# A change to a kernel

A Trainium2 kernel in raw Bass. Each change is traced through the code before it is run; then its result is given, and at the end why.

## The inputs

From the reference program:

~~~python
kernel_name = 'mk_vit_tower_cls_d1_tok_img1024_r4_669928'
~~~

The reference program's inputs, by name, type and shape:

~~~text
x: float32 [32, 256, 256, 1]
cls_tok: float32 [1, 1, 256]
L0_tok_Wa: float32 [1024, 1]
L0_tok_ba: float32 [1]
L0_tok_Wd1: float32 [3072, 3]
L0_tok_bd1: float32 [3]
L0_tok_Wd2: float32 [12288, 3]
L0_tok_bd2: float32 [3]
L0_tok_Wd3: float32 [49152, 3]
L0_tok_bd3: float32 [3]
L0_attn_R: float32 [256, 256]
L0_ffn_gate_w: float32 [8, 256]
L0_ffn_ln_gamma: float32 [256]
L0_ffn_ln_beta: float32 [256]
L0_ffn_fc1s: float32 [8, 1024, 256]
L0_ffn_b1s: float32 [8, 1024]
L0_ffn_fc2s: float32 [8, 256, 1024]
L0_ffn_b2s: float32 [8, 256]
~~~

## The kernel

This version passes the check below. Parts that the changes do not touch are left out, as marked.

~~~python
from contextlib import ExitStack
import concourse.bass as bass
from concourse import mybir
ALU = mybir.AluOpType
ACT = mybir.ActivationFunctionType
AX_X = mybir.AxisListType.X
F32 = mybir.dt.float32
F32R = mybir.dt.float32r
BF16 = mybir.dt.bfloat16
F16 = mybir.dt.float16
I32 = mybir.dt.int32
P = 128
NB = 32
HB = 16
NH = 2
D = 256
NT = 257
NE = 8
NF = 1024
KTOK = NB * NT // NE
NJ = 10
# ... lines 22 to 27 stand in the diff
EPS = 1e-5
MASKED = -1.0e9
PARTS = ((0, 0), (0, 1), (1, 0))
ROUNDS = 12
# ... lines 32 to 34 left out
for _name, _n in [("ident", P), ("same", P), ("before", P), ("causal", P),
                  ("sign", 3), ("slot", 9), ("batch", 1), ("diag", CG), ("pick", NJ), ("fold", P), ("mixed", 4 * CG), ("blocks", P),
                  ("owner", 5), ("rep1", P), ("rep2", P), ("rep3", 2 * P), ("levels", 5 * ROUNDS + 3)]:
# ... lines 38 to 40 left out
def build_program(nc, x, cls_tok, Wa, ba, Wd1, bd1, Wd2, bd2, Wd3, bd3, R, gate_w, gate_wT, gamma, beta,
                  fc1T, b1, fc2T, b2, b2T, const, out, debug=None):
    ctx = ExitStack()
    with ctx:
        def sb(name, shape, dt=F32):
            return ctx.enter_context(nc.sbuf_tensor(name, shape, dt))
        def sem(name):
            return ctx.enter_context(nc.semaphore(name))
        rows = nc.dram_tensor("rows", [NB * NT, DG], F32).ap()
        out_rows = out.rearrange("b t d -> (b t) d")
        bank = [ctx.enter_context(nc.psum_tensor(f"bank{i}", [P, 512], F32)) for i in range(8)]
        Zb, Hb, Tb, Rb, Sb, Pb, Ab0, Ab1 = bank
        Ab = [Ab0, Ab1]
# ... lines 54 to 95 left out
        mm2 = sb("mm2", [P, 2])
# ... lines 97 to 124 left out
        def sb(name, shape, dt=F32):
            return phase.enter_context(nc.sbuf_tensor(name, shape, dt))
# ... lines 127 to 130 left out
        def cut(n):
            a[0] += n
            assert a[0] <= 10816, a[0]
            return ARENA[:, a[0] - n:a[0]]
        WP = cut(NH * D * NJ).rearrange("p (h c j) -> p h c j", h=NH, c=D)
        wp_end = a[0]
        bsum = [{lv: cut((D >> lv) * 3) for lv in (1, 2, 3)} for _ in range(NH)]
        band = {lv: cut(3 * (D >> lv) * 3).rearrange("p (k m) -> p k m", k=3) for lv in (1, 2, 3)}
        bandA = cut(32)
        Xc = [cut(NH * D).rearrange("p (h c) -> p h c", h=NH) for _ in range(2)]
        L1 = cut(NH * 128).rearrange("p (h c) -> p h c", h=NH)
        late, a[0] = a[0], wp_end
        I2 = cut(NH * 64).rearrange("p (h c) -> p h c", h=NH)
        I1 = cut(NH * 128).rearrange("p (h c) -> p h c", h=NH)
        OP = [cut(LEAF * P).rearrange("p (g m) -> p g m", g=LEAF) for _ in range(2)]
        Ex = [cut(NH * DG).rearrange("p (h c) -> p h c", h=NH) for _ in range(2)]
        assert a[0] <= late - 2 * NH * D - NH * 128
# ... lines 148 to 154 stand in the diff
        hc = [sb(f"hc{i}", [P, NH, D]) for i in range(4)]
        gwb = sb("gwb", [P, NE, D])
        clsb = sb("clsb", [P, D])
        ET = [sb(f"ET{i}", [P, 2, NT]) for i in range(2)]
        GT = [sb(f"GT{i}", [P, 2, NE + NT]) for i in range(2)]
        H1 = [sb(f"H1{i}", [P, NH, D]) for i in range(4)]
# ... lines 161 to 171 left out
        TUG = sb("TUG", [P, NB, NH, NE])
        TEG = sb("TEG", [P, NB, NH, NE])
# ... lines 174 to 181 left out
        CX = sb("CX", [P, DG])
        ch = sb("ch", [P, DG])
# ... lines 184 to 189 left out
        WH = [[ctx.enter_context(nc.sbuf_tensor(f"w{l}{'hl'[i]}{eh}", [P, k, n], F32R)) for i in range(2)]
              for l, k, n in ((1, 2, NF), (2, 8, D)) for eh in range(2)]
# ... lines 192 to 194 left out
        raw = ctx.enter_context(nc.sbuf_tensor("raw", [P, 2 * NF], F32))
# ... lines 196 to 198 left out
        ob = [ctx.enter_context(nc.sbuf_tensor(f"ob{i}", [P, D], F32)) for i in range(3)]
        yg = [ctx.enter_context(nc.sbuf_tensor(f"yg{i}", [P, 9, DG], F32)) for i in range(2)]
        names = """ld_const ld_x0 ld_x1 ld_x2 ld_x3 ld_par ld_band0 ld_band1 ld_band2 ld_band3 ld_bias ld_cls cvt wp wp_part wp_v rep lg_mm lg_m lg_r z_mm z_c z_e bw_t bw_c w8_mm w8 wide
# ... lines 202 to 208 stand in the diff
            if not isinstance(count, int) or count > 0:
                eng.wait_ge(s[name], count)
        def apart(eng):
            eng.nop(nofuse=True)
# ... lines 213 to 225 left out
        def spread_blocks(ops, m):
            blocks = OB[:, bass.ds(m.n, 1), :].rearrange("p b (g k) -> p (b g) k", k=CG)
# ... lines 228 to 233 left out
        def steps(eng, emit, ahead=1):
# ... lines 235 to 237 left out
            for k in range(HEAD):
                emit(*images(0, k, True))
            with eng.Fori(HEAD // UNROLL, TAIL // UNROLL) as i:
                for k in range(UNROLL):
                    emit(*images(i, k, False))
            for k in range(TAIL, NB + LAG):
                emit(*images(0, k, True))
        class Job:
            def __init__(self, el, k):
                self.k, self.el, self.eh, self.c = k % 6, el + k // 6, k // 3 % 2, k % 3
                self.q, self.j, self.p = self.el * 2 + self.eh, el * 6 + k, k % 2
                self.e = self.q
                self.half, self.group = (self.q // 4, self.q % 4) if isinstance(self.q, int) else (1, self.q - 4)
                self.q_next = not (isinstance(self.q, int) and self.q == NE - 1)
                self.t0, self.t1 = CHUNKS[self.c]
# ... lines 253 to 260 stand in the diff
        OT_AT, OB_AT = (2, 4, 6), (3, 5, 7)
        TURN_AT, HIGH_AT, LOW_AT, BACK_AT = 3, 4, 5, 6
        WHIGH_AT = (1, 3)
        def flat(weights, half):
            return weights[:, :, :].rearrange("p a b -> p (a b)")[:, half * NF:(half + 1) * NF]
        def second(prev, f):
            cut = CUT[3 if prev.c < 2 else 2]
            return [(n // len(TERMS), n % len(TERMS)) for n in range(cut[f - 1] if f else 0, cut[f])]
        def ring(job, f):
            return (job.k * 8 + f) % 3
        def spread(tiles, at, steps_):
            return [tile for i, tile in enumerate(tiles) if (i + 1) * steps_ // (len(tiles) + 1) == at]
        def back_bank(t):
# ... lines 274 to 282 stand in the diff
                last = isinstance(el, int) and el == 3
                emit(Job(el, k - 1) if k or not isinstance(el, int) or el else None, Job(el, k),
                     Job(el, k + 1) if not last or k < 5 else None,
                     [(Job(el, f), t) for f, t in tiles if not last])
            for k in range(6):
                one(0, k)
            with eng.Fori(1, 3) as el:
                for k in range(6):
                    one(el, k)
            for k in range(6):
                one(3, k)
            emit(Job(3, 5), None, None, [])
        block = ctx.enter_context(nc.Block())
        @block.sync
        def _(sp):
# ... lines 298 to 325 left out
            sp.dma_start(cls_rows[:, D:DG], vcls[0:NB, :]).then_inc(s["cls_st"], 16)
            out_img = out.rearrange("b t d -> b (t d)")
            rows_img = rows.rearrange("(b t) d -> b (t d)", b=NB)
            def emit(_t, _nxt, _a, _b, _c, _d, _e, m):
                if m:
                    dst = out_img[bass.ds(m.n, 1), D:].rearrange("b (h p d) -> p (b h) d", h=NH, p=P)
                    sp.wait_ge(s["base"], m.n + 1)
                    sp.dma_start(dst, Bs[m.p][:, :, :]).then_inc(s[f"base_st{m.p}"], 16)
                    dst = rows_img[bass.ds(m.n, 1), DG:].rearrange("b (h p d) -> p (b h) d", h=NH, p=P)[:, :, 0:D]
                    sp.wait_ge(s["yp"], m.n + 1)
                    sp.dma_start(dst, Yp[m.p][:, :, :]).then_inc(s[f"yp_st{m.p}"], 16)
# ... lines 337 to 351 left out
            sp.wait_ge(s["gt_v"], 2)
            for h in range(NH):
                sp.dma_start(vt[:, :, h, :], GL[:, :, h, :]).then_inc(s["vt_st"], 16)
# ... lines 355 to 364 left out
        def _(po):
# ... lines 366 to 372 left out
            def columns(m):
                after(po, "xc", m.n)
                after(po, "z_done", m.n - 1)
                xv = XS[:, :, :, bass.ds(m.n, 1), :].rearrange("p h g b c -> p h g (b c)")
# ... lines 377 to 379 left out
                g.tensor_tensor(dst[:, :, 128:256].rearrange("p h (g c) -> p h g c", c=CG // 2), x0, x1, ALU.subtract)
                po.wait_ge(s["xc_l"], m.n + 1)
                g.tensor_tensor(dst[:, :, 0:64], L1[:, :, 0::2], L1[:, :, 1::2], ALU.add)
                g.tensor_tensor(dst[:, :, 64:128], L1[:, :, 0::2], L1[:, :, 1::2], ALU.subtract).then_inc(s["xc"], 1)
            def operators(m):
# ... lines 385 to 402 stand in the diff
                if m:
                    po.wait_ge(s["st1"], m.n + 1)
                after(po, "base", t.n - LAG - 1)
                apart(po)
                g.tensor_scalar(A6[:, 0:4], st[:, 1:8:2], EPS, None, ALU.add)
                g.tensor_scalar(nm[t.p][:, :], st[:, 0:8:2], -1.0, None, ALU.mult)
                g.tensor_scalar(A6[:, 4:6], st[:, 5:8:2], 1.0 + EPS, EPS * EPS, ALU.mult, ALU.add)\
                    .then_inc(s["var"], 1)
                po.wait_ge(s["var"], t.n + 1)
                g.tensor_tensor(st[:, 8:14], A6[:, :], mhalf[:, :], ALU.pow).then_inc(s["pow"], 1)
                po.wait_ge(s["pow"], t.n + 1)
                apart(po)
                g.tensor_tensor(N6[t.p][:, 0:4], st[:, 8:12], nm[t.p][:, :], ALU.mult)
                g.tensor_tensor(N6[t.p][:, 4:6], st[:, 12:14], nm[t.p][:, 2:4], ALU.mult)
                g.tensor_scalar(O1[t.p][:, :], st[:, 10:12], 1.0, None, ALU.add).then_inc(s["nrm"], 1)
                g.tensor_copy(TST[:, bass.ds(t.n, 1), :].rearrange("p b k -> p (b k)"), st[:, :]).then_inc(s["tab"], 1)
                if not isinstance(t.n, int) or t.n < NB - 1:
                    if isinstance(t.n, int) and t.n == HEAD - 1:
                        po.wait_ge(s["w8"], 2)
                    operators(t.plus(1))
                if nxt:
                    columns(nxt)
                if isinstance(t.n, int) and t.n == 0:
                    po.wait_ge(s["cls_d"], 2)
                    g.tensor_tensor(cpw[:, 2:4], cpw[:, 0:2], mhalf[:, 0:2], ALU.pow).then_inc(s["cls_p"], 1)
                if isinstance(t.n, int) and t.n == 2:
                    for q in range(2, 4):
                        po.wait_ge(s[f"ld_x{q}"], 16)
# ... lines 431 to 435 left out
            operators(Step(0, 0))
            po.wait_ge(s["st_set"], 2)
            steps(po, emit, 2)
# ... lines 439 to 445 stand in the diff
                for half in range(2):
                    po.wait_ge(s[f"wld{half}"], (layer + 1) * 16)
                    g.tensor_copy(flat((w1s, w2s)[layer][0][0], half), raw[:, half * NF:(half + 1) * NF])\
                        .then_inc(s["whi"], 1)
                    low(0, 0, layer, half)
            tok = bass.IndirectOffsetOnAxis
            def gather(job, t):
                eh, m = job.eh, SLOTS[t]
                po.wait_ge(s["ixd"], job.q * 9 + t + 1)
                apart(po)
# ... lines 456 to 458 left out
            def keep_index(job):
                eh = job.eh
# ... lines 461 to 466 stand in the diff
            def scatter(job, t):
                m = SLOTS[t]
# ... lines 469 to 473 left out
                apart(po)
# ... lines 475 to 481 left out
            po.wait_ge(s["vt_st"], 32)
# ... lines 483 to 485 left out
            def emit(prev, cur, nxt, _tiles):
                split = nxt and cur.q_next and cur.c != 1
                far = Job(cur.el, cur.k + 2) if cur and (cur.q_next or cur.c == 0) else None
                if far and isinstance(far.q, int) and far.q == 0:
                    far = None
                tail = prev and prev.c == 2
                for u in range(3):
                    if prev and not tail:
                        scatter(prev, prev.t0 + u)
                    if far:
                        gather(far, far.t0 + u)
                    if split and u:
                        low(1 - cur.eh, cur.q + 1, cur.c // 2, u - 1)
                for u in range(3):
                    if tail:
                        scatter(prev, prev.t0 + u)
                if cur and cur.c == 1 and cur.q_next:
                    keep_index(Job(cur.el, cur.k + 2))
            jobs(po, emit)
        @block.scalar
        def _(act):
# ... lines 507 to 511 left out
            A = nc.scalar
# ... lines 513 to 518 left out
            def mix_exp(i):
                act.wait_ge(s["z_c"], 3 * i + 3)
                A.activation(z2[:, i, 1:NJ], z2[:, i, 1:NJ], ACT.Exp)
                A.activation(z2[:, i, 0:1], zz[:, i, 0:1], ACT.Exp, scale=-1.0).then_inc(s["z_e"], 1)
# ... lines 523 to 528 left out
            def base_rows(m, h):
                if h == 0:
                    after(act, f"base_st{m.p}", m.h * 16)
                half = A.activation(Bs[m.p][:, h, :], H1[m.r][:, h, :], ACT.Identity,
# ... lines 533 to 535 left out
            def emit(t, _nxt, _a, b, c, d, _e, m):
                if isinstance(t.n, int) and t.n == EARLY + 8:
                    act.wait_ge(s["gt_c"], 6)
                    A.activation(GM[:, 0:EARLY, :, :], GL[:, 0:EARLY, :, :], ACT.Tanh).then_inc(s["gt_t"], 1)
                if isinstance(t.n, int) and t.n == 2:
                    act.wait_ge(s["cls_d"], 3)
                    A.activation(cgl[:, :], cgl[:, :], ACT.Tanh).then_inc(s["cls_a"], 1)
                if isinstance(t.n, int) and t.n == 3:
                    act.wait_ge(s["lg_mm"], 2)
                    mix_exp(1)
                if c:
                    after(act, "sm", c.n - 1)
                    act.wait_ge(s["et"], c.n + 1)
                    A.activation(ET[c.p][:, :, 1:NT], Tb[:, :].rearrange("p (c t) -> p c t", c=2), ACT.Copy)\
# ... lines 550 to 562 stand in the diff
                if d:
                    after(act, "av", d.n - 1)
                    act.wait_ge(s["pt"], d.n + 1)
                    A.activation(PTS[d.p][:, :], Pb[:, 0:384], ACT.Copy).then_inc(s["pt_ev"], 1)
                if old:
                    base_rows(old, 1)
                if c:
                    act.wait_ge(s["er"], c.n + 1)
                    A.activation(GT[c.p][:, :, NE + 1:], Rb[:, :].rearrange("p (c t) -> p c t", c=2), ACT.Copy)\
                        .then_inc(s["er_ev"], 1)
                if b:
                    after(act, "av", b.n - 3)
                    act.wait_ge(s["nrm"], t.n + 1)
                    for h in range(NH):
                        last = A.activation(Ex[b.r][:, h, 0:D], hc[b.r][:, h, :], ACT.Identity,
                                            bias=N6[t.p][:, h:h + 1], scale=ST[t.p][:, 8 + h:9 + h])
                    last.then_inc(s["hcE"], 1)
                if m:
                    after(act, f"yp_st{m.p}", m.h * 16)
                    act.wait_ge(s["nrm"], t.n + 1)
                    for h in range(NH):
                        last = A.activation(Yp[m.p][:, h, :], H1[m.r][:, h, :], ACT.Identity,
# ... lines 585 to 593 left out
            A.activation(levelp, cst("levels"), ACT.Copy).then_inc(s["levels"], 1)
            def high(eh, q, layer, half):
                hi = (w1s, w2s)[layer][eh][0]
                act.wait_ge(s[f"wld{half}"], (q * 2 + layer + 1) * 16)
                A.activation(flat(hi, half), raw[:, half * NF:(half + 1) * NF], ACT.Copy).then_inc(s["whi"], 1)
            def high_rows(job):
                after(act, "hmm", (job.j - 1) * 8)
                for d in range(2):
                    act.wait_ge(s["yr"], job.j * 2 + d + 1)
                    A.activation(yT[job.p][0][:, d, 0:job.w], bank[2 + d][:, 0:job.w], ACT.Copy).then_inc(s["yhi"], 1)
            act.wait_ge(s["gt_c"], 12)
            A.activation(GM[:, EARLY:NB, :, :], GL[:, EARLY:NB, :, :], ACT.Tanh).then_inc(s["gt_t"], 1)
            A.activation(gelu0[:, :], GM[:, 0, 0, 0:1], ACT.Gelu_apprx_tanh)
            act.wait_ge(s["v_set"], 1)
# ... lines 608 to 616 left out
            def hidden(cur, f):
# ... lines 618 to 621 left out
                A.activation(h[:, 0:cur.w], h[:, 0:cur.w], ACT.Gelu_apprx_tanh,
                             bias=b1s[:, bass.ds(cur.e, 1), f]).then_inc(s["hact"], 1)
                act.wait_ge(s["hact"], n)
                A.activation(hT[cur.p][0][:, f, 0:cur.w], h[:, 0:cur.w], ACT.Copy).then_inc(s["hhi"], 1)
            def weighed(prev, t):
# ... lines 627 to 635 left out
                A.activation(ob[t % 3][0:m, :], src, ACT.Copy,
                             scale=yg[prev.eh][0:m, t, bass.ds(prev.e + D, 1)]).then_inc(s["omul"], 1)
            def emit(prev, cur, nxt, _tiles):
                for f in SLICES:
                    if cur:
                        hidden(cur, f)
                    if cur and cur.q_next and cur.c != 1 and f in WHIGH_AT:
                        high(1 - cur.eh, cur.q + 1, cur.c // 2, WHIGH_AT.index(f))
                    if nxt and f == HIGH_AT:
                        high_rows(nxt)
                    if prev and prev.c < 2 and f in OB_AT:
                        weighed(prev, prev.t0 + OB_AT.index(f))
                    if prev and prev.c == 2 and f == BACK_AT:
                        for t in range(prev.t0, prev.t1):
                            weighed(prev, t)
# ... lines 651 to 654 left out
        def _(pe):
# ... lines 656 to 729 left out
            def emit(t, _nxt, a, _b, c, d, _e, _m):
# ... lines 731 to 760 left out
                if d:
                    after(pe, "pt_ev", d.n)
                    pe.wait_ge(s["eg_ev"], d.n + 1)
                    pe.wait_ge(s["pexp"], d.n + 1)
                    for q, c0 in enumerate((1, 130, 258)):
                        last = T.transpose(Pb[:, q * P:(q + 1) * P], Pr[d.p][:, c0:c0 + P], ident)
                    last.then_inc(s["pt"], 1)
                if c:
                    keys(c, 1)
                if early and t.n == 3:
# ... lines 771 to 777 stand in the diff
                    T.matmul(Ab[1][:, 0:DG], PTS[d.p][:, 2 * P:3 * P], Ex[d.r][:, 1, :], start=False, stop=True)\
                        .then_inc(s["av"], 1)
                if c:
                    after(pe, "pexp", c.n)
                    pe.wait_ge(s["er_ev"], c.n + 1)
                    for h, (c0, w) in enumerate(((0, W0), (W0, W1))):
                        for j in range(2):
                            T.matmul(Sb[:, c0:c0 + w], ET[c.p][:, j, 1 + h * P:1 + (h + 1) * P], GT[c.p][:, j, 0:w],
                                     start=(j == 0), stop=False)
                        last = T.matmul(Sb[:, c0 + w - P:c0 + w], identb[:, :], causalb[:, :], start=False, stop=True)
# ... lines 788 to 790 left out
            steps(pe, emit)
            pe.wait_ge(s["vsp_t"], 2)
            for h in range(NH):
                for eh in range(2):
                    q = 2 * h + eh
                    last = T.transpose(bank[0][:, q * P:(q + 1) * P],
                                       GV[:, h, eh, :, :].rearrange("p e b -> p (e b)"), ident)
            last.then_inc(s["vsp"], 1)
            for r in range(ROUNDS):
                for eh in range(2):
                    after(pe, f"pass{eh}", r - 1)
                    total = bank[1 + 2 * eh + r % 2]
# ... lines 803 to 806 left out
                    T.matmul(total[:, 0:2], samen[:, :], cna[eh][:, :], start=False, stop=True).then_inc(s[f"thr{eh}"], 1)
            for eh in range(2):
                pe.wait_ge(s[f"pass{eh}"], ROUNDS - 1)
                total = bank[1 + 2 * eh + ROUNDS % 2]
                T.matmul(total[:, 0:2], cst("same"), kcol[:, 2:4], start=True, stop=False)
                pe.wait_ge(s[f"by_v{eh}"], ROUNDS + 1)
                T.matmul(total[:, 0:2], sameh[:, :], cnd[eh][:, :], start=False, stop=True).then_inc(s[f"thr{eh}"], 1)
            for eh in range(2):
                pe.wait_ge(s[f"pass{eh}"], ROUNDS + 1)
            def asked(half, total):
                pe.wait_ge(s["tk_c"], 2 * half + 1)
                T.matmul(total[:, 0:1], cst("same"), cgt[:, half:half + 1], start=True, stop=True)
                T.matmul(total[:, 1:2], cst("before"), tot[:, half:half + 1], start=True, stop=True).then_inc(s["tk_mm"], 1)
            def begun(half, total):
                pe.wait_ge(s["tk_c"], 2 * half + 2)
                T.matmul(total[:, 2:3], cst("before"), tot[:, half:half + 1], start=True, stop=True).then_inc(s["tk_mm"], 1)
            asked(0, bank[2])
            begun(0, bank[2])
            def place(job, t):
                n, m = job.q * 9 + t, SLOTS[t]
                split = isinstance(job.q, int) and job.q == 0
                if t == 0:
# ... lines 829 to 835 stand in the diff
                         stop=True).then_inc(s["smm"], 1)
            def turn(job):
                after(pe, "yt", job.j * 2)
                pe.wait_ge(s[f"gat{job.eh}{job.c}"], 48 * (job.el + 1))
                for d in range(2):
                    for t in range(job.t0, job.t1):
                        m, at = SLOTS[t], (t - job.t0) * P
                        last = T.transpose(bank[2 + d][:, at:at + m], yg[job.eh][0:m, t, d * P:(d + 1) * P],
                                           ident[0:m, 0:m])
                    last.then_inc(s["yt_t"], 1)
            def first(cur, f):
                after(pe, "hlo", cur.j * 8 + f - 2)
                if f == 2 and isinstance(cur.j, int) and cur.j == 0:
                    pe.wait_ge(s["smc"], 9)
                for n, (d, i, k) in enumerate((d, i, k) for d in range(2) for i, k in PARTS):
                    if f == 0 and n % 3 == 0:
                        pe.wait_ge(s["yt"], cur.j * 2 + d + 1)
                    last = T.matmul(Lb[ring(cur, f)][:, 0:cur.w], w1s[cur.eh][i][:, d, f * P:(f + 1) * P],
                                    yT[cur.p][k][:, d, 0:cur.w], start=(n == 0), stop=(n == 5))
# ... lines 855 to 878 left out
            def tail_back(prev):
                pe.wait_ge(s["oev"], prev.q * 2 + 2)
                for d in range(2):
                    for t in range(prev.t0, prev.t1):
                        m, at = SLOTS[t], (t - prev.t0) * P
                        last = T.transpose(back_bank(t)[0:m, d * P:(d + 1) * P], oT[:, d, at:at + m], ident)
                last.then_inc(s["obk"], 1)
            def emit(prev, cur, nxt, tiles):
                if cur:
                    if cur.c == 0:
                        for half in range(2):
                            pe.wait_ge(s[f"wlo{half}"], cur.q * 2 + 1)
                for f in SLICES:
                    if cur:
                        first(cur, f)
                    if prev:
                        if prev.c == 0 and f == 0:
                            for half in range(2):
                                pe.wait_ge(s[f"wlo{half}"], prev.q * 2 + 2)
                        for u, n in second(prev, f):
                            (token_term if prev.c < 2 else tail_term)(prev, u, n)
                        if prev.c == 2 and f == BACK_AT:
                            tail_back(prev)
                    if nxt and f == TURN_AT:
# ... lines 903 to 913 stand in the diff
                if t == 5:
                    turn(Job(0, 0))
            jobs(pe, emit)
        @block.vector
        def _(dve):
# ... lines 919 to 953 left out
            def link(ins):
                k[0] += 1
                ins.then_inc(s["cls_t2"], 1)
                dve.wait_ge(s["cls_t2"], k[0])
# ... lines 958 to 969 left out
            v.tensor_copy(junk[:, 0:1], CX[:, 0:1]).then_inc(s["cls_t"], 1)
# ... lines 971 to 1008 left out
            def mix_in(i):
# ... lines 1010 to 1014 left out
                v.tensor_tensor(three(z2[:, i, 1:NJ]), three(zz[:, i, 1:NJ]),
                                mx3[:, i, :].unsqueeze(2).to_broadcast([HB, 3, 3]), ALU.subtract).then_inc(s["z_c"], 1)
# ... lines 1017 to 1051 left out
            def gate_terms(b0, b1, n):
# ... lines 1053 to 1055 left out
                v.tensor_tensor(GL[:, im, :, :], TUG[:, im, :, :], wide(col(b0, b1, 14, 16), b0, b1), ALU.mult)\
                    .then_inc(s["gt_c"], 1)
                dve.wait_ge(s["gt_c"], n + 1)
                v.tensor_tensor(sd0[:, im, :], sd0[:, im, :], col(b0, b1, 8, 10, 1, 1), ALU.mult).then_inc(s["gt_c"], 1)
# ... lines 1060 to 1062 left out
                dve.wait_ge(s["gt_c"], n + 2)
                v.tensor_tensor(TEG[:, im, :, :], TEG[:, im, :, :], wide(sd0[:, im, :], b0, b1), ALU.mult)\
                    .then_inc(s["gt_c"], 1)
            def gate_sums(b0, b1, n):
                im = slice(b0, b1)
                dve.wait_ge(s["gt_c"], n + 3)
                v.tensor_tensor(GL[:, im, :, :], GL[:, im, :, :], TEG[:, im, :, :], ALU.add).then_inc(s["gt_c"], 1)
                dve.wait_ge(s["gt_c"], n + 4)
                v.tensor_tensor(GL[:, im, :, :], GL[:, im, :, :], GM[:, im, :, :], ALU.add).then_inc(s["gt_c"], 1)
            def gate_scaled(b0, b1, n):
                im = slice(b0, b1)
                dve.wait_ge(s["gt_c"], n + 5)
                v.tensor_tensor(GL[:, im, :, :], GL[:, im, :, :], wide(col(b0, b1, 10, 12), b0, b1), ALU.mult)\
                    .then_inc(s["gt_c"], 1)
            def gate_values(b0, b1, n):
                dve.wait_ge(s["gt_t"], n)
# ... lines 1079 to 1081 left out
                last.then_inc(s["vsp_t"], 1)
            def emit(t, _nxt, a, _b, c, d, _e, _m):
# ... lines 1084 to 1094 left out
                if isinstance(t.n, int) and t.n == EARLY + 6:
                    dve.wait_ge(s["tug"], EARLY)
                    dve.wait_ge(s["teg"], EARLY)
# ... lines 1098 to 1105 left out
                if a:
# ... lines 1107 to 1111 left out
                    v.tensor_tensor(I1[:, :, 1::2], I2[:, :, :], Z[:, :, 64:128], ALU.subtract).then_inc(s["inv"], 1)
                    dve.wait_ge(s["inv"], a.n + 1)
                    v.tensor_tensor(hc[a.r][:, :, 0::2], I1[:, :, :], Z[:, :, 128:256], ALU.add)
                    v.tensor_tensor(hc[a.r][:, :, 1::2], I1[:, :, :], Z[:, :, 128:256], ALU.subtract).then_inc(s["q"], 1)
# ... lines 1116 to 1121 left out
                    apart(dve)
# ... lines 1123 to 1128 left out
                    v.reciprocal(st[:, 14:16], rsm[d.p][:, :]).then_inc(s["rv"], 1)
                if early and t.n == 3:
                    mix_blocks(1)
# ... lines 1132 to 1140 stand in the diff
                    v.tensor_copy(Ex[c.r][:, :, D:DG],
                                  Sb[:, 0:NH * W0].rearrange("p (h e) -> p h e", h=NH)[:, :, 0:NE])\
                        .then_inc(s["eg_ev"], 1)
                    for h, (k0, k1) in enumerate(KEYS):
                        last = v.tensor_reduce(nmx[c.p][:, h:h + 1], Sb[:, k0:k1], AX_X, ALU.max, negate=True)
                    last.then_inc(s["nmax"], 1)
                if d:
                    after(dve, "base", d.n - 3)
# ... lines 1149 to 1155 stand in the diff
                if d:
                    dve.wait_ge(s["h1"], d.n + 1)
# ... lines 1158 to 1163 stand in the diff
                        last = v.bn_aggr(st[:, 4 + 2 * h:6 + 2 * h], bn1[:, h, :])
                    last.then_inc(s["st1"], 1)
                if early and t.n == 0:
# ... lines 1167 to 1171 left out
            steps(dve, emit)
            dve.wait_ge(s["tab"], NB + LAG)
            dve.wait_ge(s["tug"], NB)
            dve.wait_ge(s["teg"], NB)
# ... lines 1176 to 1179 left out
            for h in range(NH):
                v.tensor_scalar(GL[:, :, h, :], GM[:, :, h, :], 1.0, 0.5, ALU.add, ALU.mult).then_inc(s["gt_v"], 1)
            dve.wait_ge(s["vsp"], 1)
            last = v.tensor_copy(V[:, :, 1:NT].rearrange("p a (h t) -> p a h t", h=NH),
                                 bank[0][:, :].rearrange("p (h a t) -> p a h t", h=NH, a=2))
            last.then_inc(s["v_set"], 1)
            dve.wait_ge(s["v_set"], 1)
# ... lines 1187 to 1228 left out
            dve.wait_ge(s["levels"], 1)
# ... lines 1230 to 1239 left out
            def above(half):
                dve.wait_ge(s[f"tf{half}"], 1)
                v.tensor_scalar(ge[:, half, :], V[:, half, :], Tf[:, half:half + 1], None, ALU.is_gt, ALU.add,
                                accum_out=cgt[:, half:half + 1])
                v.tensor_scalar(eq[:, half, :], V[:, half, :], Tf[:, half:half + 1], None, ALU.is_equal, ALU.add,
                                accum_out=tot[:, half:half + 1]).then_inc(s["tk_c"], 1)
# ... lines 1246 to 1257 stand in the diff
            def ranked(half):
                link(v.tensor_tensor_scan(sc[:, half, :], one[:, :], ge[:, half, :], 0.0, ALU.mult, ALU.add))
                v.tensor_copy(tot[:, half:half + 1], sc[:, half, NT - 1:NT]).then_inc(s["tk_c"], 1)
            def slots(half):
                v.tensor_tensor(TB[:, half, 0:NT], sc[:, half, :], ge[:, half, :], ALU.subtract)
                v.tensor_copy(TB[:, half, NT:NT + 1], cst("batch"))
            def slots_of_images(half, total):
                h, n = slice(half, half + 1), slice(NT + 1, NT + 2)
                dve.wait_ge(s["tk_c"], 2 * half + 2)
                dve.wait_ge(s["tk_mm"], 2 * half + 2)
                v.tensor_tensor(fin[:, h], total[:, 2:3], tot[:, h], ALU.add)
                v.tensor_copy(beg[:, h], total[:, 2:3])
                link(v.tensor_copy(TB[:, half, n], total[:, 2:3]))
                link(v.tensor_copy(mm2[:, h], TB[:, half, n]))
                v.tensor_tensor(TB[:, half, NT + 2:NT + 3], beg[:, h], mm2[:, h], ALU.subtract)
                for e in range(2):
                    last = v.tensor_tensor((begM, finM)[e][:, :, half], (beg, fin)[e][:, h].to_broadcast([P, 5]),
                                           cst("owner"), ALU.mult)
                last.then_inc(s["tc"], 1)
# ... lines 1277 to 1283 stand in the diff
            s["ohu"] = sem("slots_begun")
            s["row"] = sem("row_chain")
            def one_hot(job, c0=0, c1=KTOK, begun="ohu", done="ohd"):
                after(dve, "smm", job.q * 9)
                v.tensor_scalar(ohu[:, c0:c1], iot[:, c0:c1], begM[:, bass.ds(job.group, 1), job.half], None, ALU.is_ge)\
                    .then_inc(s[begun], 1)
                dve.wait_ge(s[begun], job.q + 1)
                v.scalar_tensor_tensor(out=oh[:, c0:c1], in0=iot[:, c0:c1], scalar=finM[:, bass.ds(job.group, 1), job.half],
                                       in1=ohu[:, c0:c1], op0=ALU.is_lt, op1=ALU.mult).then_inc(s[done], 1)
            def place(job, t):
                m, n = SLOTS[t], job.q * 9 + t
                if t == 0:
                    if not isinstance(job.q, int) or job.q > 1:
                        for c in range(3):
                            dve.wait_ge(s[f"gat{job.eh}{c}"], 48 * job.el)
# ... lines 1299 to 1301 left out
                v.tensor_scalar(rk[0:m, t:t + 1], cst("slot")[0:m, t:t + 1], B[0:m, NT + 1:NT + 2], B[0:m, NT + 2:NT + 3],
                                ALU.subtract, ALU.subtract)
# ... lines 1304 to 1306 left out
                v.tensor_scalar(jk[0:m, :], B[0:m, 0:NT], rk[0:m, t:t + 1], None, ALU.is_le, ALU.add,
                                accum_out=pos[0:m, t:t + 1]).then_inc(s["smc"], 1)
                dve.wait_ge(s["smc"], n + 1)
                v.tensor_scalar(idx[job.eh][0:m, t:t + 1], pos[0:m, t:t + 1], rowf[0:m, t:t + 1], None, ALU.add)\
                    .then_inc(s["ixd"], 1)
# ... lines 1312 to 1318 left out
            def low_rows(job):
                for d in range(2):
                    dve.wait_ge(s["yhi"], job.j * 2 + d + 1)
                    v.tensor_tensor(yT[job.p][1][:, d, 0:job.w], bank[2 + d][:, 0:job.w],
                                    yT[job.p][0][:, d, 0:job.w], ALU.subtract).then_inc(s["yt"], 1)
            def low_hidden(cur, f):
                dve.wait_ge(s["hhi"], cur.j * 8 + f + 1)
                v.tensor_tensor(hT[cur.p][1][:, f, 0:cur.w], Lb[ring(cur, f)][:, 0:cur.w],
                                hT[cur.p][0][:, f, 0:cur.w], ALU.subtract).then_inc(s["hlo"], 1)
            def with_bias(prev, t):
                m = SLOTS[t]
                if t == 0:
                    dve.wait_ge(s[f"bld{prev.eh}"], (prev.el + 1) * 16)
                dve.wait_ge(s["om"], prev.q * 6 + t + 1)
                if t < 2:
                    after(dve, "omul", prev.q * 9)
                else:
                    dve.wait_ge(s["omul"], prev.q * 9 + t - 1)
                v.tensor_tensor(ot[t % 2][0:m, :], bank[4 + t % 2][0:m, 0:D], b2b[prev.eh][0:m, :], ALU.add)\
                    .then_inc(s["oadd"], 1)
            def tail_bias(prev, d):
                dve.wait_ge(s["omt"], prev.q * 2 + d + 1)
                if d == 0:
                    after(dve, "obk", prev.q)
                apart(dve)
                v.tensor_scalar(oT[:, d, :], bank[4 + d][:, 0:TAIL_W], b2c[:, bass.ds(prev.e, 1), d], None,
# ... lines 1345 to 1377 stand in the diff
            for t in range(3):
                place(Job(0, 0), t)
            one_hot(Job(0, 0), 3 * P, KTOK, "ohu", "ohd")
# ... lines 1381 to 1385 left out
            jobs(dve, emit)
def constants():
# ... lines 1388 to 1436 left out
    levels = [k * 0.25 ** (r + 1) for r in range(ROUNDS) for k in range(4)] + [0.25 ** (r + 1) for r in range(ROUNDS)]
    put("levels", np.tile(np.array(levels + [0.5 ** 25, 0.5 ** 24, 0.5 ** 25]), (P, 1)))
# ... lines 1439 to 1477 left out
~~~

## The check

Each version is built for the chip and then run in the instruction-level simulator with its race detector on. The run must end, and the outputs must be finite and agree with the reference within bounds. A version can fail by a data race, a semaphore race, a deadlock, NaN or inf, wrong values, a read of memory that it has not written, or a refusal by the build. The simulator fills memory that was never written with NaN and refuses most reads of bytes that still belong to an earlier tile.

## Change 1, to the kernel above

~~~diff
--- before.py
+++ after.py
@@ -22,6 +22,7 @@
 CG = 8
 DG = D + NE
 LEAF = 4
+PIECE = 256
 SLOTS = [P] * 8 + [KTOK - 8 * P]
 CHUNKS = [(0, 3), (3, 6), (6, 9)]
 TAIL_W = sum(SLOTS[6:])
@@ -148,7 +149,6 @@
         a[0] = 0
         Ex += [cut(NH * DG).rearrange("p (h c) -> p h c", h=NH) for _ in range(2)]
         PTS = [cut(384) for _ in range(2)]
-        U = [cut(NH * DG).rearrange("p (h c) -> p h c", h=NH) for _ in range(2)]
         assert a[0] <= wp_end
         a[0] = late
         Pr = [cut(388) for _ in range(2)]
@@ -202,7 +202,7 @@
             cls_d cls_p cls_a cls_t et0 et_cls g_cls cls_st cls_g zero
             xc xc_l z_done i4 inv q st0_b st0 var pow nrm st_set hcE et et_ev er er_ev eg_ev sm nmax pexp pt pt_ev av u h1 rv
             st1_b st1 tug teg base yp tab base_st0 base_st1 yp_st0 yp_st1
-            gt_c gt_t gt_v vt_st vsp_t vsp levels v_set thr0 thr1 tc by_v0 by_v1 by_a0 by_a1 pass0 pass1 next0 next1 try0 try1 tlo0 tlo1 tf0 tf1 tk_c tk_mm oh_begun oh_first
+            gt_c gt_t gt_v vt_st vsp_t vsp levels v_set thr0 thr1 tc by_v0 by_v1 by_a0 by_a1 pass0 pass1 next0 next1 try0 try1 tlo0 tlo1 tf0 tf1 tk_c tk_read tk_mm oh_begun oh_first
             ohd smm smc ixc ixd wld0 wld1 bld0 bld1 whi wlo0 wlo1 hhi hlo yhi yr gat00 gat01 gat02 gat10 gat11 gat12 yt_t yt hmm hact om oadd omul omt oev obk scat0 scat1 scat2 idc""".split()
         s = {n: sem(n) for n in names}
         def after(eng, name, count):
@@ -253,8 +253,8 @@
                 self.w = sum(SLOTS[self.t0:self.t1])
         def place_bank(job, t):
             return bank[6 + t % 2] if isinstance(job.q, int) and job.q == 0 else bank[7]
-        def OTHERS(job):
-            return job and isinstance(job.j, int) and job.j == 3
+        def at_job(job, j):
+            return job and isinstance(job.j, int) and job.j == j
         SLICES = range(NF // P)
         CUT = {3: (11, 22, 32, 42, 52, 62, 72, 72), 2: (10, 20, 30, 40, 48, 48, 48, 48)}
         TERMS = [(f, i, k) for f in SLICES for i, k in PARTS]
@@ -274,9 +274,8 @@
             return bank[4 + t % 2][:, 0:D] if t < 8 else bank[4][:, D:2 * D]
         def jobs(eng, emit):
             def one(el, k):
-                if isinstance(el, int) and el == 0 and k < 3:
-                    both = [(3, t) for t in range(9)] + [(6, t) for t in range(9)]
-                    tiles = both[(0, 7, 12)[k]:(7, 12, 18)[k]]
+                if isinstance(el, int) and el == 0:
+                    tiles = [(3 + k // 2 * 3, t) for t in ((0, 1, 2, 3), (4, 5, 6, 7, 8))[k % 2]]
                 else:
                     far = k // 3 * 3 + 6
                     tiles = [(far, t) for t in range(*((0, 0), (0, 4), (4, 9))[k % 3])]
@@ -385,18 +384,8 @@
                 after(po, "z_done", m.n - 1)
                 apart(po)
                 spread_blocks(g, m).then_inc(s["wide"], 1)
-            def emit(t, nxt, _a, b, _c, d, e, m):
+            def emit(t, nxt, _a, b, _c, _d, _e, m):
                 st = ST[t.p]
-                if d:
-                    po.wait_ge(s["eg_ev"], d.n + 1)
-                    apart(po)
-                    g.tensor_copy(TEG[:, bass.ds(d.n, 1), :, :].rearrange("p b h e -> p (b h) e"), Ex[d.r][:, :, D:DG])\
-                        .then_inc(s["teg"], 1)
-                if e:
-                    po.wait_ge(s["u"], e.n + 1)
-                    apart(po)
-                    g.tensor_copy(TUG[:, bass.ds(e.n, 1), :, :].rearrange("p b h e -> p (b h) e"), U[e.p][:, :, D:DG])\
-                        .then_inc(s["tug"], 1)
                 if b:
                     after(po, "hcE", b.n - 1)
                     po.wait_ge(s["st0"], b.n + 1)
@@ -439,7 +428,9 @@
             def low(eh, q, layer, half):
                 hi, lo = (w1s, w2s)[layer][eh]
                 po.wait_ge(s["whi"], (q * 2 + layer) * 2 + half + 1)
-                rest = g.tensor_tensor(flat(lo, half), raw[:, half * NF:(half + 1) * NF], flat(hi, half), ALU.subtract)
+                for c0 in range(0, NF, PIECE):
+                    rest = g.tensor_tensor(flat(lo, half)[:, c0:c0 + PIECE], raw[:, half * NF + c0:half * NF + c0 + PIECE],
+                                           flat(hi, half)[:, c0:c0 + PIECE], ALU.subtract)
                 rest.then_inc(s[f"wlo{half}"], 1)
             po.wait_ge(s["gt_v"], 2)
             for layer in range(2):
@@ -461,6 +452,8 @@
                 if not isinstance(job.q, int) or job.q > 1:
                     for r in range(3):
                         po.wait_ge(s[f"scat{r}"], (job.q - 1) * 48)
+                elif job.q == 1:
+                    po.wait_ge(s["ixd"], 2 * 9)
                 apart(po)
                 g.tensor_copy(sidx[eh][:, 0:8], idx[eh][:, 0:8])
                 g.tensor_copy(sidx[eh][0:SLOTS[8], 8:9], idx[eh][0:SLOTS[8], 8:9]).then_inc(s["idc"], 1)
@@ -550,13 +543,17 @@
                         .then_inc(s["et_ev"], 1)
                 if d:
                     after(act, "pt", d.n - 1)
-                    after(act, "u", d.n - 1)
+                    after(act, "tug", d.n - 1)
                     after(act, "rv", d.n - 1)
                     act.wait_ge(s["nmax"], d.n + 1)
                     A.activation(Pr[d.p][:, 0:129], Sb[:, KEYS[0][0]:KEYS[0][1]], ACT.Exp, bias=nmx[d.p][:, 0:1],
                                  accum_out=rsm[d.p][:, 0:1])
                     A.activation(Pr[d.p][:, 129:386], Sb[:, KEYS[1][0]:KEYS[1][1]], ACT.Exp, bias=nmx[d.p][:, 1:2],
                                  accum_out=rsm[d.p][:, 1:2]).then_inc(s["pexp"], 1)
+                    act.wait_ge(s["eg_ev"], d.n + 1)
+                    apart(act)
+                    A.activation(TEG[:, bass.ds(d.n, 1), :, :].rearrange("p b h e -> p (b h) e"), Ex[d.r][:, :, D:DG],
+                                 ACT.Copy).then_inc(s["teg"], 1)
                 old = t.back(LAG + 1) if not isinstance(t.n, int) or t.n > LAG else None
                 if old:
                     base_rows(old, 0)
@@ -771,7 +768,8 @@
                     mix_spread(1)
                     pe.wait_ge(s["lg_m"], 2)
                 if d:
-                    after(pe, "u", d.n)
+                    after(pe, "h1", d.n)
+                    after(pe, "tug", d.n)
                     pe.wait_ge(s["pt_ev"], d.n + 1)
                     T.matmul(Ab[0][:, 0:DG], PTS[d.p][:, 0:P], Ex[d.r][:, 0, :], start=True, stop=True)
                     T.matmul(Ab[1][:, 0:DG], PTS[d.p][:, P:2 * P], Ex[d.r][:, 0, :], start=True, stop=False)
@@ -829,7 +827,9 @@
                     pe.wait_ge(s["oh_first" if split else "ohd"], job.q + 1)
                 if t == 3 and split:
                     pe.wait_ge(s["ohd"], 1)
-                if t == 0 and isinstance(job.q, int) and job.q == 3:
+                if t == 4 and isinstance(job.q, int) and job.q == 2:
+                    pe.wait_ge(s["tk_read"], 2)
+                if t == 4 and isinstance(job.q, int) and job.q == 3:
                     pe.wait_ge(s["tc"], 2)
                 after(pe, "smc", n - 1 if isinstance(job.q, int) and job.q == 0 else n)
                 T.matmul(place_bank(job, t)[0:m, 0:NT + 3], oh[:, t * P:t * P + m], TB[:, job.half, :], start=True,
@@ -903,11 +903,12 @@
                         turn(nxt)
                     for tile in spread(tiles, f, 8):
                         place(*tile)
-                    if OTHERS(cur):
-                        if f == 1:
-                            asked(1, bank[7])
-                        if f == 5:
-                            begun(1, bank[7])
+                    if at_job(cur, 3) and f == 0:
+                        pe.wait_ge(s["smc"], 2 * 9 + 4)
+                        asked(1, bank[7])
+                    if at_job(cur, 5) and f == 0:
+                        pe.wait_ge(s["smc"], 3 * 9 + 4)
+                        begun(1, bank[7])
             pe.wait_ge(s["tc"], 1)
             for t in range(9):
                 place(Job(0, 0), t)
@@ -1132,9 +1133,9 @@
                 if d:
                     dve.wait_ge(s["av"], d.n + 1)
                     for h in range(NH):
-                        last = v.scalar_tensor_tensor(out=U[d.p][:, h, :], in0=CX[:, :],
+                        last = v.scalar_tensor_tensor(out=Ab[h][:, 0:D], in0=CX[:, 0:D],
                                                       scalar=Pr[d.p][:, 129 * h:129 * h + 1],
-                                                      in1=Ab[h][:, 0:DG], op0=ALU.mult, op1=ALU.add)
+                                                      in1=Ab[h][:, 0:D], op0=ALU.mult, op1=ALU.add)
                     last.then_inc(s["u"], 1)
                 if c:
                     dve.wait_ge(s["sm"], c.n + 1)
@@ -1149,7 +1150,7 @@
                     dve.wait_ge(s["u"], d.n + 1)
                     dve.wait_ge(s["rv"], d.n + 1)
                     for h in range(NH):
-                        last = v.scalar_tensor_tensor(out=H1[d.r][:, h, :], in0=U[d.p][:, h, 0:D],
+                        last = v.scalar_tensor_tensor(out=H1[d.r][:, h, :], in0=Ab[h][:, 0:D],
                                                       scalar=st[:, 14 + h:15 + h], in1=hc[d.r][:, h, :],
                                                       op0=ALU.mult, op1=ALU.add)
                     last.then_inc(s["h1"], 1)
@@ -1158,6 +1159,12 @@
                     for h in range(NH):
                         last = v.bn_stats(bn1[:, h, :], H1[d.r][:, h, :])
                     last.then_inc(s["st1_b"], 1)
+                    apart(dve)
+                    for h in range(NH):
+                        last = v.scalar_tensor_tensor(out=TUG[:, bass.ds(d.n, 1), h, :].rearrange("p b e -> p (b e)"),
+                                                      in0=CX[:, D:DG], scalar=Pr[d.p][:, 129 * h:129 * h + 1],
+                                                      in1=Ab[h][:, D:DG], op0=ALU.mult, op1=ALU.add)
+                    last.then_inc(s["tug"], 1)
                     dve.wait_ge(s["st1_b"], d.n + 1)
                     apart(dve)
                     for h in range(NH):
@@ -1246,12 +1253,15 @@
             def ranked_at(half):
                 dve.wait_ge(s["tk_c"], 2 * half + 1)
                 link(v.tensor_tensor_scan(sc[:, half, :], one[:, :], eq[:, half, :], 0.0, ALU.mult, ALU.add))
-            def taken(half, total):
+            def asked_for(half, total):
                 h = slice(half, half + 1)
                 dve.wait_ge(s["tk_mm"], 2 * half + 1)
                 v.tensor_scalar(need[:, h], total[:, 0:1], -1.0, float(KTOK), ALU.mult, ALU.add)
-                link(v.tensor_copy(mm2[:, h], total[:, 1:2]))
+                v.tensor_copy(mm2[:, h], total[:, 1:2]).then_inc(s["tk_read"], 1)
+                dve.wait_ge(s["tk_read"], half + 1)
                 link(v.tensor_tensor(need[:, h], need[:, h], mm2[:, h], ALU.subtract))
+            def taken(half):
+                h = slice(half, half + 1)
                 link(v.scalar_tensor_tensor(out=eq[:, half, :], in0=sc[:, half, :], scalar=need[:, h],
                                             in1=eq[:, half, :], op0=ALU.is_le, op1=ALU.mult))
                 link(v.tensor_tensor(ge[:, half, :], ge[:, half, :], eq[:, half, :], ALU.add))
@@ -1277,7 +1287,8 @@
                 dve.wait_ge(s["tc"], half + 1)
             above(0)
             ranked_at(0)
-            taken(0, bank[2])
+            asked_for(0, bank[2])
+            taken(0)
             ranked(0)
             slots(0)
             slots_of_images(0, bank[2])
@@ -1345,33 +1356,32 @@
                                 ALU.add).then_inc(s["oev"], 1)
             def emit(prev, cur, nxt, tiles):
                 for f in SLICES:
+                    if prev and prev.c == 2 and f in OT_AT[0:2]:
+                        tail_bias(prev, OT_AT.index(f))
                     if cur:
                         low_hidden(cur, f)
-                    if prev and f in OT_AT:
-                        u = OT_AT.index(f)
-                        if prev.c < 2:
-                            with_bias(prev, prev.t0 + u)
-                        elif u < 2:
-                            tail_bias(prev, u)
+                    if prev and prev.c < 2 and f in OT_AT:
+                        with_bias(prev, prev.t0 + OT_AT.index(f))
                     if nxt and f == TURN_AT:
                         scaled(nxt)
                     if nxt and f == LOW_AT:
                         low_rows(nxt)
+                    if at_job(cur, 2) and f == 0:
+                        above(1)
+                    if at_job(cur, 2) and f == 2:
+                        ranked_at(1)
+                    if at_job(cur, 3) and f == 1:
+                        asked_for(1, bank[7])
+                    if at_job(cur, 3) and f == 3:
+                        taken(1)
+                    if at_job(cur, 4) and f == 2:
+                        ranked(1)
+                    if at_job(cur, 4) and f == 5:
+                        slots(1)
+                    if at_job(cur, 5) and f == 1:
+                        slots_of_images(1, bank[7])
                     for tile in spread(tiles, f, 8):
                         place(*tile)
-                    if OTHERS(cur):
-                        if f == 0:
-                            above(1)
-                        if f == 1:
-                            ranked_at(1)
-                        if f == 2:
-                            taken(1, bank[7])
-                        if f == 4:
-                            ranked(1)
-                        if f == 6:
-                            slots(1)
-                        if f == 7:
-                            slots_of_images(1, bank[7])
             dve.wait_ge(s["ld_par"], 112)
             dve.wait_ge(s["zero"], 2)
             one_hot(Job(0, 0), 0, 3 * P, "oh_begun", "oh_first")
~~~

### Trace

1. Hunks in order.
- `PIECE = 256` added.
- `U` cut removed from ARENA.
- Semaphore `tk_read` added.
- `OTHERS` becomes `at_job(job, j)`.
- `jobs.one`: new tile schedule for `el == 0`.
- Pool `emit`: TEG and TUG copies removed, with waits `eg_ev`, `u`.
- Pool `low`: four subtracts of 256 columns, increment on the last.
- `keep_index`: wait `ixd >= 18` for q = 1.
- ACT: `u` wait becomes `tug`; ACT now copies `Ex[..., D:DG]` to TEG.
- PE AV matmuls: wait `h1`, `tug` instead of `u`.
- PE `place`: new waits at t = 4 (`tk_read`, `tc`).
- PE `asked(1)`, `begun(1)` on bank[7] at jobs 3 and 5, f = 0.
- DVE: `u` written in place into `Ab[h][:, 0:D]`; H1 reads Ab; TUG written by DVE.
- `taken` split into `asked_for` and `taken`.
- DVE `emit`: reorder; the half-1 chain is spread over jobs 2 to 5.

2. Tile schedule. New, el = 0: k0 Job3 (q1) t0-3; k1 q1 t4-8; k2 Job6 (q2) t0-3; k3 q2 t4-8; k4 Job9 (q3) t0-3; k5 q3 t4-8. Old: q3 at k4 (0-3) and k5 (4-8), the same. For el = 1, k1 places q4 t0-3 (half 1). All nine tiles of each q stay in ascending order, so `smc` and `ixd` counts n = q*9+t hold. Slices from `spread`: four tiles give (i+1)*8//5 = 1,3,4,6; five give 1,2,4,5,6.

3. Are gathers and index copies still satisfiable? Pool at cur k gathers Job k+2: k0 none, k1 q1 t0-2, k2 q1 t3-5, k3 q1 t6-8, k4 q2 t0-2, k5 q2 t3-5. `gather` waits `ixd >= q*9+t+1`, and every tile is placed at or before the job that gathers it. `keep_index(Job(0,3))` at k1 comes after gathers of only t0-2 of q1; it reads idx[1][:, 0:9], and the new wait `ixd >= 18` covers q1 t8, placed at k1 f6. At k4, `keep_index` q2 waits `scat{r} >= 48`, and no `ixd`. Its idx[0] t3-8 are written by DVE at k2 and k3. Pool's own gathers at k4 wait `ixd >= 21` only (t2). What orders t3-8? At k4 `split` holds only for c != 1, so k4 has no `low`. Pool at k4 runs the tail scatters? prev = k3 (q1, c0), not tail: `scatter(prev, t)` waits, in omitted lines, on the weighed output `omul` of q1 tiles, produced by ACT at k4 f3,5,7, after `oadd` from DVE at k4 f2,4,6. DVE's k3 places precede those in the DVE queue, and their completion is carried by later DVE increments. The same shape holds for q3: its t4-8 are placed at k5, and its `keep_index` runs at el1 k1. The ordering for q2 goes through the same chain; the exact wait of `scatter` is not printed.

4. DVE `place` t = 0 for q2 waits `gat0c >= 48*1`: q0's gathers, issued before the jobs. For q2 at k2 it overwrites idx[0]; the `idc` wait is in omitted lines. The write moves later than before (k1 to k2), which adds no new edge.

5. `one_hot` for the next q is called from omitted lines (1312-1318). It waits `smm >= q*9`; order of q is unchanged. q4 needs begM half 1 from `slots_of_images(1)` at k5 f1. If `one_hot(q4)` follows q3's last place (k5 f6), it comes after. The line is left out.

6. bank[7] with `asked(1)`. PE at k3 f0: waits `smc >= 22`, that is DVE's read of q2 t3 (n = 21), and `tk_c >= 3` from `above(1)` at k2 f0. Reads of B by the earlier `rk` op precede the `smc` op on DVE. DVE `asked_for(1)` at k3 f1 waits `tk_mm >= 3`, reads columns 0:2, increments `tk_read` to 2. PE's place q2 t4 at k3 f1 waits `tk_read >= 2`. Cycle? DVE k3 f1 first runs `low_hidden(cur,1)`, needing PE `first(cur,1)`, which precedes PE's place at f1. `asked_for` comes before DVE's place of t4. PE `first(cur,2)` follows the place. No cycle; the bank is handed over cleanly.

7. `begun(1)` at k5 f0: waits `smc >= 31` (q3 t3, n = 30, k4 f6) and `tk_c >= 4` (`ranked(1)`, k4 f2). `slots_of_images(1)` at k5 f1 waits `tk_mm >= 4`, increments `tc` to 2; PE place q3 t4 waits `tc >= 2`. Both PSUM reads precede the `tc` op and the linked copy. `ranked(1)` overwrites `tot[:,1]`, read by `asked(1)`: DVE waited `tk_mm >= 3` in `asked_for`. Closed. `slots(1)` reads sc after the link in `ranked`.

8. `mm2` RAW: `asked_for` writes need and mm2, then waits `tk_read`; the increment sits on the second of two DVE ops, replacing the link that sat on the same op. `link` counts are trace-time and the chain stays in el = 0, outside the `Fori`.

9. In-place `u`. One PSUM tensor input (`in1`), fp32 output, scalar from SBUF: legal per the Trainium skill's "PSUM — Partial Sum Buffer", which allows one PSUM tensor input. H1: `in0` PSUM, `in1` SBUF, after `u >= n+1`. TUG: `in1` PSUM columns 256:264, untouched by the in-place write, so TUG = CX*p + A, the old U value. The next AV group uses `start=True`, so the bits do not matter. PE waits `h1 >= n` and `tug >= n` before overwriting Ab.

10. WAR on Pr[d.p]: TUG reads Pr columns 0 and 129; ACT's write for image n (same slot as n-2) waits `tug >= n-1`, which is image n-2's increment. Since `tug` follows `u` on DVE with a wait between, both readers are covered. No cycle: it refers to an earlier step.

11. TEG copy on ACT: waits `eg_ev >= n+1`, produced by DVE in the previous step (c stage); ACT's earlier `nmax >= n+1` already follows it. WAR on Ex[r][..., D:DG]: DVE rewrites slot r four images later after `sm`, from PE, which waited `pexp`; ACT's `pexp` of a later image follows the copy in ACT's queue. TEG readers wait `teg >= EARLY` and `NB`; ACT reaches these in-loop at stage d, DVE at step EARLY+6, so no cycle. ACT at EARLY+8 waits `gt_c`, later. Each image still increments once.

12. Bank conflict: ACT reads Sb and Pb, DVE touches Ab; TUG reads Ab only between `av` and the PE's `tug` wait. No second engine is in Ab.

13. Pool `low` in pieces: disjoint columns, one increment on the last. Each Q7 core handles its own partitions in FIFO order, so the last completion covers the earlier pieces. `wlo` also frees `raw`, with the same count.

14. `tail_bias` moved before `low_hidden` at f = 2, 4. It waits `omt`, from PE `tail_term` in `second(prev, f)`: CUT[2] = 10,20,30,40,48; u0 ends at term 23 (f2), u1 at term 47 (f4). PE at f2 first runs `first(cur,2)`, waiting `hlo >= j*8+0`, satisfied. At f4 `first(cur,4)` waits `hlo >= j*8+2` (slices 0,1), done. PE at f3 needs `hlo >= j*8+1`. Among this job's `first` calls, DVE's `low_hidden(2)` is needed only by `first(cur,5)`. PE at f3 `turn(nxt)` waits `yt` and `gat`, and places at f1,f3 wait `smc` for earlier tiles, placed by DVE at earlier f. DVE `tail_bias(1)` at f4 blocks before its f4 place; PE's f4 place follows the tail terms. No cycle. At k3 (prev.c = 2) the `tk_read` wait at f1 is met by DVE f1.

15. Removing `U` only lowers `a[0]` under `wp_end`. Removed pool waits guarded only U and the Ex copy, now covered in steps 9-11.

16. No certain fault is found. The riskiest new access is `asked(1)` writing bank[7] between places, closed by `smc >= 22` and `tk_read >= 2`; next is `keep_index` q2, resting on omitted waits. The version is expected to pass.

Verdict before the run: it passes the check (chance of passing: 66 in 100).

### Result

The version passed the check. It also gave the right result on a Trainium2 chip.

## Why change 1 passed

A near version failed with a data race:

~~~text
RaceCondition: Single-core race (core 0)
READ(idx1) without proper synchronization with prior op WRITE(idx1) which is DVE instruction #1126, but this READ is only synchronized with DVE instructions through #1122.
Prior Instruction I-9327 : DVE TensorScalarPtr wait:S[smc]>=18 out=[dt.int32@idx1_set+8:[[9, 4], [1, 1]]] in=[dt.float32@pos_set+8:[[9, 4], [1, 1]], dt.float32@rowf_set+8:[[9, 4], [1, 1]]] op0=AluOpType.add reverse0=False op1=AluOpType.bypass reverse1=False apply_transpose=False is_tensor_scalar_addr=False is_scalar_tensor_tensor=False is_tensor_tensor_scan=False negate_second_output=False  update:S[ixd]++1
[cut]
~~~

From that version to this one:

~~~diff
--- before.py
+++ after.py
@@ -453,4 +453,6 @@
                     for r in range(3):
                         po.wait_ge(s[f"scat{r}"], (job.q - 1) * 48)
+                elif job.q == 1:
+                    po.wait_ge(s["ixd"], 2 * 9)
                 apart(po)
                 g.tensor_copy(sidx[eh][:, 0:8], idx[eh][:, 0:8])
~~~

The exposed place is Pool's `keep_index` for q = 1, which copies all nine columns of `idx[eh]` into `sidx[eh]`. The new schedule `[(3 + k // 2 * 3, t) for t in ((0, 1, 2, 3), (4, 5, 6, 7, 8))[k % 2]]` has DVE write q1's tiles 4 to 8 during job 1. Pool calls `keep_index(Job(cur.el, cur.k + 2))` in that same job. By then it has gathered only tiles 0 to 2 of q1, so it has seen `ixd >= 12` (9 + 2 + 1), and the `scat` waits are skipped for q = 1.

The line that holds it is `po.wait_ge(s["ixd"], 2 * 9)`. Tile 8 of q1 has n = 9 + 8 = 17, and its write brings `ixd` to 18.

The near version lacks that wait. The message names the writer, I-9327: a DVE op with `wait:S[smc]>=18`, output `idx1_set+8` on 4 partitions, `update:S[ixd]++1`. That is `place` for q1, t = 8. The reader is cut off in the message. The added wait stands only in `keep_index`, and the one line there that reads column 8 is `g.tensor_copy(sidx[eh][0:SLOTS[8], 8:9], idx[eh][0:SLOTS[8], 8:9])`.

The rule, from the message and the Trainium skill's "Trainium Architecture — The Big Picture": engines synchronize only through semaphores, so a Pool read of bytes DVE writes needs a wait that covers that write.

The trace in hindsight. Step 3 decided it: `ixd >= 18` covers q1 t8. Step 16 ranked bank[7] and `keep_index` q2 riskier and did not name this access.

Steps rechecked:
- Step 2, "Old: q3 at k4 (0-3)": `Job(0, far)` with far = 9 has el = 1, eh = 1, q = 3, so this holds; no correction.
- Step 3, "at k4 wait `ixd >= 21` only (t2)" holds; its ordering through `scatter` rested on left-out lines.
- Step 14, "`low_hidden(2)` is needed only by `first(cur,5)`" holds (`hlo >= j*8+3`), for `first`.
- Step 14, "places at f1,f3" is false: the only job with `prev.c == 2` that places tiles is k3 of el = 0, and its five tiles fall at f = 1, 2, 4, 5, 6, none at f3.
- Step 7, "Both PSUM reads" undercounts: `slots_of_images` reads `total[:, 2:3]` three times, the linked copy being the third; all three come before the `tc` increment.

The slips in steps 7 and 14 do not change their conclusions. Steps 3 (q2), 4 and 5 rested on left-out lines; the pass settles them for the checker.

To carry over. When a change moves the job in which a producer writes columns of a shared table, list every reader on another engine that takes the whole table, and compare the highest semaphore count it has waited for with the count of the last column's write.
